# A change to a kernel

A Trainium2 kernel in Tile for eight cores. Each change is traced through the code before it is run; then its result is given, and at the end why.

## The inputs

From the reference program:

~~~python
kernel_name = 'mk_conv_attn_hybrid_d2_conv_nhwc96_b0d37e'
~~~

The reference program's inputs, by name, type and shape, before any split over the cores:

~~~text
x: bfloat16 [4, 64, 64, 96]
L0_conv_ln_gamma: bfloat16 [96]
L0_conv_ln_beta: bfloat16 [96]
L0_conv_W_in: bfloat16 [96, 4896]
L0_conv_b_in: bfloat16 [4896]
L0_conv_W_out: bfloat16 [96, 96]
L0_conv_b_out: bfloat16 [96]
L1_attn_Wqkv: bfloat16 [96, 288]
L1_attn_bqkv: bfloat16 [288]
L1_attn_Wff: bfloat16 [96, 96]
L1_attn_bff: bfloat16 [96]
L1_ffn_W1: bfloat16 [384, 96]
L1_ffn_b1: bfloat16 [384]
L1_ffn_W2: bfloat16 [96, 384]
L1_ffn_b2: bfloat16 [96]
~~~

## The kernel

This version passes the check below.

~~~python
import numpy as np
import ml_dtypes
import concourse.bass as bass
from concourse import mybir
from concourse.libnrt import get_dma_mask_from_physical, logical_to_physical_core_id
from concourse.libnrt import PhysicalAddress
BF = mybir.dt.bfloat16
F32 = mybir.dt.float32
F16 = mybir.dt.float16
U16 = mybir.dt.uint16
AL = mybir.AluOpType
AF = mybir.ActivationFunctionType
ET = mybir.EngineType
LNEXP = "natural_log_exp_and_others"
RELU = ("ADD", "ADD", "DDD", "DDD")
FIN = "DDDD"
RUN = 514
SIGMOID = "sigmoid_and_others"
NU = 24
PLAN = ((0, 2, 0, 0, 128), (2, 4, 1, 0, 128), (4, 6, 2, 0, 128), (6, 7, 3, 0, 64), (7, 8, 3, 64, 64))
ONE_BF2 = float(np.array([1, 1], ml_dtypes.bfloat16).view(np.float32)[0])
ONE_HF2 = float(np.array([1, 1], np.float16).view(np.float32)[0])
C = 96
H = 48
T = 4096
CH = 512
NCH = T // CH
NG = 4
GRP = 512
MAGIC = float(3 * 2 ** 30)
def input_shard_spec():
    return {"x": (("core_a", "core_b"), None, None, None)}
def _tables():
    bf = np.zeros((128, 128 + 144 + 96 + 96 + 64 + 96 + 64 * 12), np.float32)
    off = {}
    pos = 0
    def put(name, arr):
        nonlocal pos
        off[name] = (pos, arr.shape[0], arr.shape[1])
        bf[: arr.shape[0], pos:pos + arr.shape[1]] = arr
        pos += arr.shape[1]
    put("ident", np.eye(128, dtype=np.float32))
    ind = np.zeros((128, 144), np.float32)
    for cg in range(3):
        for p in range(128):
            ind[p, cg * 48 + cg * 16 + p // 8] = 1.0
    put("ind", ind)
    j = -1.0 / 96.0
    jhi = float(np.float32(j).astype(ml_dtypes.bfloat16))
    put("jhi", np.full((96, 96), jhi, np.float32))
    put("jlo", np.full((96, 96), j - jhi, np.float32))
    oh = np.zeros((96, 64), np.float32)
    for k in range(8):
        oh[:, k * 8 + k] = 1.0
    put("oh", oh)
    hm = np.zeros((96, 96), np.float32)
    for h in range(6):
        hm[h * 16:(h + 1) * 16, h * 16:(h + 1) * 16] = 16.0
    put("hm", hm)
    sel = np.zeros((8, 8 * 96), np.float32)
    for k in range(8):
        sel[k, k * 96:(k + 1) * 96] = 1.0
    put("sel", sel)
    f = np.zeros((96, 288), np.float32)
    f[:, 0:96] = np.eye(96) - 1.0 / 96.0
    for c in range(96):
        g = c // 3
        f[g * 3:(g + 1) * 3, 96 + c] = 1.0 / 3.0
    f[:, 192:288] = np.eye(96)
    return bf.astype(ml_dtypes.bfloat16), off, f
def kernel(tc, ins, outs):
    nc = tc.nc
    out = outs[0]
    x = ins["x"]
    tab, off, ftab = _tables()
    tab_d = nc.inline_tensor(tab, name="tab_bf")
    ftab_d = nc.inline_tensor(ftab, name="tab_f32")
    one_d = (nc.inline_tensor(np.ones((1, T), ml_dtypes.bfloat16), name="one_bf"),
             nc.inline_tensor(np.ones((1, T), np.float16), name="one_hf"))
    W_in, b_in = ins["L0_conv_W_in"], ins["L0_conv_b_in"]
    with (
        tc.sbuf_pool(name="const", bufs=1) as cp,
        tc.sbuf_pool(name="work", bufs=2) as wp,
    ):
        yo = cp.tile([H, NG * GRP], BF, name="yo")
        s1o = cp.tile([C, C], BF, name="s1o")
        gath = [cp.tile([128, 8, 384], BF, name="gath%d" % g) for g in range(NG)]
        with tc.manual_schedule():
            work = body(nc, tc, ins, out, x, tab, off, tab_d, ftab_d, one_d, W_in, b_in,
                        cp, wp, yo, s1o, gath)
            next(work)
            with tc.collective(
                replica_groups=[list(range(8))],
                shared_outs=[yo[:], s1o[:], *[g[:] for g in gath]],
                sems=6 + NG,
            ) as cc:
                try:
                    work.send(cc)
                except StopIteration:
                    pass
def peer(arm, rank):
    logical = arm.logical - arm.logical % 8 + rank
    phys = logical_to_physical_core_id(logical, arm.node_id_4)
    pa = PhysicalAddress.from_phys(phys, node_id=arm.node_id_4)
    return pa, get_dma_mask_from_physical(arm.pa.phys, phys)
def body(nc, tc, ins, out, x, tab, off, tab_d, ftab_d, one_d, W_in, b_in,
         cp, wp, yo, s1o, gath):
    nc.scalar.preload_act_table_set(LNEXP)
    ones = cp.tile([128, 512], BF, name="ones")
    nc.vector.memset(ones[:].bitcast(F32), ONE_BF2)
    tabs = cp.tile([128, tab.shape[1]], BF, name="tabs")
    nc.sync.dma_start(out=tabs[:, 0:128], in_=tab_d[:, 0:128])
    xt = cp.tile([128, 8, 4, C], BF, name="xt")
    xv = x.rearrange("b h w c -> (b h w) c").rearrange("(m p j) c -> p m j c", p=128, j=4)
    for i, eng in enumerate((nc.scalar, nc.sync, nc.scalar, nc.sync)):
        eng.dma_start(out=xt[:, 2 * i:2 * i + 2], in_=xv[:, 2 * i:2 * i + 2])
    nc.scalar.dma_start(out=tabs[:, 128:], in_=tab_d[:, 128:])
    ftabs = cp.tile([C, 288], F32, name="ftabs")
    nc.gpsimd.dma_start(out=ftabs[:], in_=ftab_d[:, :])
    gamb = cp.tile([C, 1], BF, name="gamb")
    nc.gpsimd.dma_start(out=gamb[:], in_=ins["L0_conv_ln_gamma"].rearrange("(n o) -> n o", o=1))
    betab = cp.tile([C, 1], BF, name="betab")
    nc.gpsimd.dma_start(out=betab[:], in_=ins["L0_conv_ln_beta"].rearrange("(n o) -> n o", o=1))
    def K(name):
        o, r, n = off[name]
        return tabs[0:r, o:o + n]
    ident = K("ident")
    i96 = ident[0:C, 0:C]
    hb_sp = nc.sync.partition_id() % 2
    hb_pe = nc.tensor.partition_id() % 2
    NW = 3 * H + 3 * 768
    W = cp.tile([C + 1, NW], BF, name="W")
    Wn = cp.tile([128, NW], F16, name="Wn")
    nc.vector.memset(Wn[C:128, :].bitcast(F32), 0.0)
    b_in2 = b_in.rearrange("(o n) -> o n", o=1)
    big_in = W_in[:, 3 * C:].rearrange("c (k n) -> c k n", k=3)
    big_b = b_in2[:, 3 * C:].rearrange("c (k n) -> c k n", k=3)
    for base, dst in ((2 * C, 0), (0, H)):
        nc.sync.dma_start(out=W[0:C, dst:dst + H], in_=W_in[:, bass.ds(hb_sp * H + base, H)])
        nc.sync.dma_start(out=W[C:C + 1, dst:dst + H], in_=b_in2[:, bass.ds(hb_sp * H + base, H)])
    Wv = W[:, 3 * H:].rearrange("c (k n) -> c k n", k=3)
    nc.sync.dma_start(out=Wv[0:C], in_=big_in[:, :, bass.ds(hb_sp * 768, 768)])
    nc.sync.dma_start(out=Wv[C:C + 1], in_=big_b[:, :, bass.ds(hb_sp * 768, 768)])
    nc.sync.dma_start(out=W[0:C, 2 * H:3 * H], in_=W_in[:, bass.ds(hb_sp * H + C, H)])
    nc.sync.dma_start(out=W[C:C + 1, 2 * H:3 * H], in_=b_in2[:, bass.ds(hb_sp * H + C, H)])
    AO, BO, CO = 3 * H, 3 * H + 768, 3 * H + 1536
    xT = cp.tile([128, T], BF, name="xT")
    xn = cp.tile([128, T], F16, name="xn")
    nc.vector.memset(xT[C:128, :].bitcast(F32), ONE_BF2)
    ua = cp.tile([128, NG * GRP], BF, name="ua")
    w1 = cp.tile([128, 3, C], BF, name="w1")
    nc.gpsimd.dma_start(out=w1[:], in_=ins["L1_ffn_W1"].rearrange("(b p) c -> p b c", p=128))
    w2 = cp.tile([C, 384], BF, name="w2")
    nc.gpsimd.dma_start(out=w2[:], in_=ins["L1_ffn_W2"][:, :])
    b1 = cp.tile([128, 3, 1], BF, name="b1")
    nc.gpsimd.dma_start(out=b1[:], in_=ins["L1_ffn_b1"].rearrange("(b p o) -> p b o", p=128, o=1))
    b2 = cp.tile([128, C], BF, name="b2")
    nc.gpsimd.dma_start(out=b2[:], in_=ins["L1_ffn_b2"].rearrange("(o n) -> o n", o=1).to_broadcast([128, C]))
    Ib = cp.tile([128, C], BF, name="Ib")
    nc.vector.memset(Ib[C:128, :], 0.0)
    nc.gpsimd.dma_start(out=Ib[0:C, :], in_=tab_d[0:C, 0:C])
    nc.gpsimd.dma_start(out=Ib[C:C + 1, :], in_=ins["L0_conv_b_out"].rearrange("(o n) -> o n", o=1))
    Wqkv = cp.tile([128, 288], BF, name="Wqkv")
    nc.vector.memset(Wqkv[C:128, :], 0.0)
    nc.gpsimd.dma_start(out=Wqkv[0:C, :], in_=ins["L1_attn_Wqkv"][:, :])
    nc.gpsimd.dma_start(out=Wqkv[C:C + 1, :], in_=ins["L1_attn_bqkv"].rearrange("(o n) -> o n", o=1))
    Wff = cp.tile([C, C], BF, name="Wff")
    nc.gpsimd.dma_start(out=Wff[:], in_=ins["L1_attn_Wff"][:, :])
    bff = cp.tile([1, C], BF, name="bff")
    nc.gpsimd.dma_start(out=bff[:], in_=ins["L1_attn_bff"].rearrange("(o n) -> o n", o=1))
    nc.gpsimd.memset(xn[C:128, :].bitcast(F32), ONE_HF2)
    nc.gpsimd.memset(ua[C:128, :].bitcast(F32), ONE_BF2)
    for g in gath:
        nc.gpsimd.memset(g[:].rearrange("p a b -> p (a b)").bitcast(F32), 0.0)
    cc = yield
    Wo = cp.tile([H, 2, C], BF, name="Wo")
    nc.sync.dma_start(out=Wo[:, 0, :], in_=ins["L0_conv_W_out"][bass.ds(hb_sp * H, H), :])
    nc.sync.dma_start(out=Wo[:, 1, :], in_=ins["L0_conv_W_out"][bass.ds(H - hb_sp * H, H), :])
    eps = cp.tile([128, 2], F32, name="eps")
    nc.vector.memset(eps[:, 0:1], 1e-5)
    nc.vector.memset(eps[:, 1:2], 1e-3)
    du = cp.tile([C, T + 1], F16, name="du")
    nc.vector.memset(du[:, 0:1], 0.0)
    gd = cp.tile([H, T], F16, name="gd")
    ysb = [cp.tile([H, 2, 4 * p[4]], BF, name="ysb%d" % i) for i, p in enumerate(PLAN)]
    xo = cp.tile([128, NG * GRP], BF, name="xo")
    t_tok = cp.tile([128, NG, 4, C], F32, name="t_tok")
    u_tok = [cp.tile([128, PLAN[i][4] // 32, C + 1], BF, name="u_tok%d" % i) for i in range(len(PLAN))]
    for u in u_tok:
        nc.gpsimd.memset(u[:, :, C:C + 1], 1.0)
    M = cp.tile([128, C], BF, name="M")
    nc.vector.memset(M[C:128, :], 0.0)
    W1T = cp.tile([C, 3, 128], F16, name="W1T")
    W2T = cp.tile([128, 3, C], F16, name="W2T")
    b1f = cp.tile([128, 3], F32, name="b1f")
    b2h = cp.tile([128, C], F16, name="b2h")
    WqT = cp.tile([C, C + 1], BF, name="WqT")
    s1 = cp.tile([C, C], BF, name="s1")
    n1 = cp.tile([C, C], BF, name="n1")
    e97 = cp.tile([1, C + 1], BF, name="e97")
    nc.vector.memset(e97[:], 0.0)
    nc.vector.memset(e97[:, C:C + 1], 1.0)
    def q_mul(ap16):
        u = ap16.bitcast(U16)
        nc.vector.tensor_scalar(u, u, MAGIC, MAGIC, AL.add, AL.subtract)
    def moments(src, name):
        n = src.shape[1]
        bs = wp.tile([128, n, 6], F32, name=name + "b")
        mv = wp.tile([128, n, 2], F32, name=name + "m")
        for q in range(n):
            nc.vector.bn_stats(bs[:, q, :], src[:, q, :])
        for q in range(n):
            nc.vector.bn_aggr(mv[:, q, :], bs[:, q, :])
        return mv
    def rstd(mv, name):
        n = mv.shape[1]
        lv = wp.tile([128, n], F32, name=name + "l")
        nc.scalar.activation(lv[:], mv[:, :, 1], AF.Ln, bias=eps[:, 0:1])
        r = wp.tile([128, n], F32, name=name + "r")
        nc.scalar.activation(r[:], lv[:], AF.Exp, scale=-0.5)
        return r
    def center(dst, src, mv, r, eng=nc.vector):
        for q in range(src.shape[1]):
            eng.tensor_scalar(dst[:, q, :], src[:, q, :], mv[:, q, 0:1], r[:, q:q + 1], AL.subtract, AL.mult)
    a_t = [cp.tile([128, 2 * RUN], F16, name="a_t%d" % i) for i in range(2)]
    gb_t = [[cp.tile([128, CH + 2 * RUN], BF, name="gb_t%d%d" % (i, j)) for j in range(2)] for i in range(3)]
    for t in a_t:
        for o in (0, RUN):
            nc.vector.memset(t[:, o:o + 2], 0.0)
    for t in gb_t:
        for o in (CH, CH + RUN):
            nc.vector.memset(t[0][:, o:o + 2], 0.0)
    idh = cp.tile([128, 128], F16, name="idh")
    nc.gpsimd.tensor_copy(idh[:], ident)
    Gs = cp.tile([C + 1, C + 1], F16, name="Gs")
    Hs = cp.tile([C + 1, C], BF, name="Hs")
    with (
        tc.psum_pool(name="psb", bufs=2) as psb,
        tc.psum_pool(name="psm", bufs=1) as psm,
    ):
        scan_phase(**{k: v for k, v in locals().items()})
    with tc.psum_pool(name="pst", bufs=1) as pst:
        tail_phase(**{k: v for k, v in locals().items() if k not in ("psb", "psm")})
def scan_phase(nc, tc, cc, ins, cp, wp, psb, psm, yo, s1o, xt, K, ident, i96, hb_pe, W, AO, BO, CO,
               gamb, betab, Wn, NW, Wo, Ib, Wqkv, Wff, bff, w1, w2, b1, b2, eps, ones, xT, xn, ua, du, gd, ysb, xo, t_tok, u_tok,
               M, W1T, W2T, b1f, b2h, WqT, s1, n1, e97, q_mul, moments, rstd, center, Gs, Hs, ftabs, hb_sp, a_t, gb_t, **_):
    def big(shape, dt, name):
        return psb.tile(shape, dt, name=name, tag="big")
    def misc(shape, name, dt=F32):
        return psm.tile(shape, dt, name=name, tag="misc", bufs=2)
    def warm(n):
        p = misc([128, CH], "warm")
        for _ in range(n):
            nc.tensor.matmul(p[:], ones[:, 0:128], ones[:], start=True, stop=True)
    fold = cp.tile([C + 1, C + 1], F16, name="fold")
    gamf = cp.tile([C, 1], F32, name="gamf")
    nc.vector.memset(fold[C:C + 1, :], 0.0)
    nc.vector.memset(fold[C:C + 1, C:C + 1], 1.0)
    sv = cp.tile([C, 1], F32, name="sv")
    cen = cp.tile([128, C], F16, name="cen")
    nc.vector.memset(cen[C:128, :], 0.0)
    nc.vector.tensor_copy(cen[0:C, :], ftabs[:, 0:96])
    nc.vector.tensor_copy(gamf[:], gamb[:])
    nc.vector.tensor_scalar(fold[0:C, 0:C], ftabs[:, 0:96], gamf[:], None, AL.mult)
    nc.vector.tensor_copy(fold[0:C, C:C + 1], betab[:])
    warm(7)
    bst = cp.tile([C, 8, 6], F32, name="bst")
    for m in range(8):
        tp = big([C, 4, 128], BF, "tp") if m % 2 else misc([C, 4, 128], "tp", BF)
        for j in range(4):
            nc.tensor.transpose(tp[:, j, :], xt[:, m, j, :], ident)
        nc.vector.bn_stats(bst[:, m, :], tp[:].rearrange("c j p -> c (j p)"))
        nc.scalar.copy(xT[0:C, m * CH:(m + 1) * CH].rearrange("c (p j) -> c j p", j=4), tp[:])
    nc.sync.dma_start(out=xo[:].rearrange("c (k h w) -> c k h w", h=1, w=256),
                      in_=xT[:].rearrange("c (k h w) -> c k h w", h=2, w=256)[:, :, bass.ds(hb_sp, 1), :])
    folded = []
    def fold_mm(i):
        e0, e1 = i * CH, min(NW, (i + 1) * CH)
        q = misc([C + 1, CH], "wfold") if i % 3 < 2 else psm.tile([C + 1, CH], F32, name="wfy", tag="y", bufs=1)
        nc.tensor.matmul(q[:, 0:e1 - e0], fold[:], W[:, e0:e1], start=True, stop=True)
        folded.append((Wn[0:C + 1, e0:e1], q[:, 0:e1 - e0]))
    st = cp.tile([C, 8], F32, name="st")
    gs = psm.tile([C, 2], F32, name="gs", tag="kv", bufs=1)
    fold_mm(0)
    warm(4)
    nc.scalar.copy(*folded[0])
    nc.vector.bn_aggr(st[:, 0:2], bst[:].rearrange("c a b -> c (a b)"))
    nc.vector.scalar_tensor_tensor(st[:, 1:2], st[:, 0:1], st[:, 0:1], st[:, 1:2], AL.mult, AL.add)
    nc.tensor.matmul(gs[:], ftabs[:, 96:192], st[:, 0:2], start=True, stop=True)
    nc.vector.tensor_copy(st[:, 2:4], gs[:])
    nc.vector.scalar_tensor_tensor(st[:, 4:5], st[:, 2:3], st[:, 2:3], st[:, 3:4], AL.mult, AL.subtract)
    nc.scalar.activation(st[:, 5:6], st[:, 4:5], AF.Ln, bias=eps[0:C, 0:1], scale=-1.0)
    nc.scalar.activation(sv[:], st[:, 5:6], AF.Exp, scale=-0.5)
    for i in (1, 2):
        fold_mm(i)
    warm(5)
    nc.vector.tensor_copy(*folded[1])
    for i in range(4):
        sl = slice(2 * i * CH, (2 * i + 2) * CH)
        nc.vector.tensor_scalar(xn[0:C, sl], xT[0:C, sl], st[:, 2:3], sv[:], AL.subtract, AL.mult)
    sel = K("sel").rearrange("p (a b) -> p a b", a=8)
    oh = K("oh").rearrange("p (a b) -> p a b", a=8)
    vs = psm.tile([8, CH], F32, name="vs", tag="kv", bufs=1)
    sqs = []
    def square_sum(i):
        for j in range(2):
            m = 2 * i + j
            nc.tensor.matmul(vs[:], oh[:, m, :], sqs[i][:, j, :], start=(m == 0), stop=(m == 7))
    for i in range(4):
        zp = big([C, 2, CH], F32, "zp")
        for j in range(2):
            m = 2 * i + j
            nc.tensor.matmul(zp[:, j, :], cen[:], xn[:, m * CH:(m + 1) * CH], start=True, stop=True)
        sq = wp.tile([C, 2, CH], BF, name="sq", tag="cgp", bufs=5)
        if i == 2:
            zs = wp.tile([C, 2, CH], F16, name="zs", tag="pas", bufs=4)
            nc.vector.tensor_copy(zs[:], zp[:])
            nc.vector.tensor_tensor(sq[:], zs[:], zs[:], AL.mult)
        else:
            nc.scalar.activation(sq[:], zp[:], AF.Square)
        sqs.append(sq)
        if i == 1:
            nc.vector.tensor_copy(*folded[2])
            fold_mm(3)
            warm(1)
        elif i == 2:
            fold_mm(4)
        if i:
            square_sum(i - 1)
    warm(1)
    square_sum(3)
    warm(6)
    lv = wp.tile([8, CH], F32, name="lv", bufs=1)
    nc.scalar.activation(lv[:], vs[:], AF.Ln, bias=eps[0:8, 1:2], scale=1.0 / 96.0)
    rf = wp.tile([8, CH], F16, name="rf", bufs=1)
    nc.scalar.activation(rf[:], lv[:], AF.Exp, scale=-0.5)
    nc.scalar.preload_act_table_set(SIGMOID)
    nc.vector.tensor_copy(*folded[3])
    nc.vector.tensor_copy(*folded[4])
    w1h = cp.tile([128, 3, C], F16, name="w1h")
    w1b = cp.tile([128, 3, C], BF, name="w1b")
    w2h = cp.tile([C, 384], F16, name="w2h")
    w2b = cp.tile([C, 384], BF, name="w2b")
    b1h = cp.tile([128, 3], F16, name="b1h")
    for h_, o_ in ((w1h[:], w1[:]), (w2h[:], w2[:]), (b1h[:], b1[:, :, 0]), (b2h[:], b2[:])):
        nc.vector.tensor_copy(h_, o_)
    for h_ in (w1h, w2h, b1h, b2h):
        q_mul(h_[:])
    nc.vector.tensor_copy(w1b[:], w1h[:])
    nc.vector.tensor_copy(w2b[:], w2h[:])
    nc.vector.tensor_copy(b1f[:], b1h[:])
    def weights(b):
        tp = misc([C, 128], "tw1", BF)
        nc.tensor.transpose(tp[:], w1b[:, b, :], ident)
        tp2 = misc([128, C], "tw2", BF)
        nc.tensor.transpose(tp2[:], w2b[:, b * 128:(b + 1) * 128], i96)
        yield
        nc.scalar.copy(W1T[:, b, :], tp[:])
        nc.scalar.copy(W2T[:, b, :], tp2[:])
    def wq():
        tq = misc([C, C + 1], "tq", BF)
        nc.tensor.transpose(tq[:], Wqkv[0:C + 1, 0:C], ident[0:C + 1, 0:C + 1])
        yield
        nc.scalar.copy(WqT[:], tq[:])
    def scale(m):
        sl = slice(m * CH, (m + 1) * CH)
        rb = misc([C, CH], "rb") if m % 4 not in (2, 3) else psm.tile([C, CH], F32, name="rb", tag=("y", "kv")[m % 4 - 2], bufs=1)
        nc.tensor.matmul(rb[:], sel[:, m, :], rf[:], start=True, stop=True)
        yield
        nc.vector.tensor_tensor(xn[0:C, sl], xn[0:C, sl], rb[:], AL.mult)
    def delta(m):
        sl = slice(m * CH, (m + 1) * CH)
        dup = misc([C, CH], "dup")
        nc.tensor.matmul(dup[:], Wn[:, 0:C], xn[:, sl], start=True, stop=True)
        yield
        nc.scalar.copy(du[:, m * CH + 1:(m + 1) * CH + 1], dup[:])
    def gate(m):
        sl = slice(m * CH, (m + 1) * CH)
        gp = misc([H, CH], "gp")
        nc.tensor.matmul(gp[:], Wn[:, C:C + H], xn[:, sl], start=True, stop=True)
        yield
        gsb[m] = wp.tile([H, CH], F16, name="gsb", bufs=4)
        nc.scalar.activation(gsb[m][:], gp[:], AF.Sigmoid)
    def gate_mul(m):
        yield
        sl = slice(m * CH, (m + 1) * CH)
        nc.vector.tensor_tensor(gd[:, sl], gsb[m][:], du[0:H, m * CH + 1:(m + 1) * CH + 1], AL.mult)
    rows, gsb = {}, {}
    def spread(m):
        yield
        c0 = m * CH
        dbc = wp.tile([128, 3, CH], F16, name="dbc")
        ubc = wp.tile([128, 3, CH], F16, name="ubc")
        for cg in range(3):
            nc.sync.dma_start(out=dbc[:, cg, :],
                              in_=du[cg * 16:(cg + 1) * 16, c0:c0 + CH].rearrange("(a o) t -> a o t", o=1).to_broadcast([16, 8, CH]))
            nc.sync.dma_start(out=ubc[:, cg, :],
                              in_=du[H + cg * 16:H + (cg + 1) * 16, c0 + 1:c0 + 1 + CH].rearrange("(a o) t -> a o t", o=1).to_broadcast([16, 8, CH]))
        rows[m] = dbc, ubc
    ind = K("ind").rearrange("p (a b) -> p a b", a=3)
    a_s, b_s, c_s, g_, cg_, yp_ = ({} for _ in range(6))
    groups = ((AO, "pa", a_s, 4), (BO, "pb", b_s, 4), (CO, "pc", c_s, 6))
    def proj(k, which):
        m, cg = divmod(k, 3)
        c0 = m * CH
        for base, name, dst, bufs in groups[which]:
            p = big([128, 2, CH], F32, name)
            for sh in range(2):
                o = base + cg * 256 + sh
                nc.tensor.matmul(p[:, sh, :], Wn[:, o:o + 255:2], xn[:, c0:c0 + CH], start=True, stop=True)
            dst[k] = wp.tile([128, 2, CH], F16, name=name + "s", bufs=bufs)
            nc.scalar.copy(dst[k][:], p[:])
    def runs(t):
        return t.rearrange("p (a b) -> p a b", b=RUN)[:, :, 2:RUN]
    def mul_a(k):
        m, cg = divmod(k, 3)
        nc.vector.tensor_tensor(runs(a_t[k % 2][:]), a_s.pop(k)[:], rows[m][0][:, cg:cg + 1, :].to_broadcast([128, 2, CH]), AL.mult)
    def mul_b(k, eng=nc.gpsimd):
        m, cg = divmod(k, 3)
        eng.tensor_tensor(runs(gb_t[cg][m % 2][:, CH:]), b_s.pop(k)[:], rows[m][1][:, cg:cg + 1, :].to_broadcast([128, 2, CH]), AL.mult)
    def scan(k, lo=0, hi=2):
        m, cg = divmod(k, 3)
        src, dst = gb_t[cg][m % 2], gb_t[cg][(m + 1) % 2]
        g_[k] = runs(dst[:, 0:2 * RUN])
        i, j = lo * RUN + 1, hi * RUN
        nc.vector.tensor_tensor_scan(dst[:, i:j], a_t[k % 2][:, i:j], src[:, CH + i:CH + j], 0.0, AL.mult, AL.add)
    def mul_c(k, sh=None):
        if sh is not None:
            if sh == 0:
                cg_[k] = wp.tile([128, 2, CH], BF, name="cgp", bufs=5)
            nc.vector.tensor_tensor(cg_[k][:, sh, :], c_s[k][:, sh, :], g_[k][:, sh, :], AL.mult)
            return
        cg_[k] = wp.tile([128, 2, CH], BF, name="cgp", bufs=5)
        eng = nc.vector if k % 3 == 0 or k == 4 or k >= NU - 4 else nc.gpsimd
        eng.tensor_tensor(cg_[k][:], c_s.pop(k)[:], g_[k], AL.mult)
    def total(k):
        m, cg = divmod(k, 3)
        if cg == 0:
            yp_[m] = psm.tile([H, CH], F32, name="yp", tag="y", bufs=1)
        for sh in range(2):
            nc.tensor.matmul(yp_[m][:], ind[:, cg, :], cg_[k][:, sh, :],
                             start=(cg == 0 and sh == 0), stop=(cg == 2 and sh == 1))
    def finish(m):
        c0 = m * CH
        i = next(i for i, p in enumerate(PLAN) if p[0] <= m < p[1])
        o = (m - PLAN[i][0]) * 256
        nc.vector.tensor_tensor(ysb[i][:, :, o:o + 256],
                                yp_[m][:].rearrange("c (h w) -> c h w", h=2),
                                gd[:, c0:c0 + CH].rearrange("c (h w) -> c h w", h=2), AL.mult)
    def send(i):
        yield
        k0, k1 = PLAN[i][0:2]
        for arm in tc.SwitchCoreId([ET.Pool], n=128):
            r = arm.logical % 8
            pa, mask = peer(arm, r ^ 1)
            cc.remote_dma(yo[:, k0 * 256:k1 * 256], ysb[i][:, 1 - r % 2, :], remote_sem=cc.sems[i],
                          pid=pa.pnc, routing_id=pa.rid, dma_engine_mask=mask)
    def arrive(i):
        yield
        k0, k1 = PLAN[i][0:2]
        cc.wait_inc(cc.sems[i], 16, acquire=[yo[:, k0 * 256:k1 * 256]])
    gram = [None]
    parts = {}
    def post_sum(i):
        k0, k1, grp, p0, rows = PLAN[i]
        n = rows // 32
        tp = parts[i, "tp"] = misc([128, n, C], "tps")
        for q in range(n):
            c0, c1 = k0 * 256 + q, k1 * 256
            nc.tensor.matmul(tp[:, q, :], xo[:, c0:c1:n], Ib[:], start=(q == 0), stop=False)
            nc.tensor.matmul(tp[:, q, :], ysb[i][:, bass.ds(hb_pe, 1), q::n], Wo[:, 0, :], start=False, stop=False)
        for q in range(n):
            c0, c1 = k0 * 256 + q, k1 * 256
            nc.tensor.matmul(tp[:, q, :], yo[:, c0:c1:n], Wo[:, 1, :], start=False, stop=(q == n - 1))
        yield
        if i == 4:
            parts[i, "mv"] = moments(tp, "pu%d" % n)
        if n == 4:
            nc.scalar.copy(t_tok[:, grp], tp[:])
            parts[i, "tp"] = t_tok[:, grp]
        else:
            th = wp.tile([128, n, C], F32, name="th")
            nc.scalar.copy(th[:], tp[:])
            if i < 4:
                parts[i, "tp"] = th
            nc.sync.dma_start(out=t_tok[p0:p0 + rows, grp].rearrange("p (e q) c -> p e (q c)", e=2),
                              in_=th[:].rearrange("p q c -> p (q c)"))
    def post_mom(i):
        yield
        parts[i, "mv"] = moments(parts[i, "tp"], "pu%d" % (PLAN[i][4] // 32))
    def post_rstd(i):
        yield
        parts[i, "r"] = rstd(parts[i, "mv"], "pu%d" % (PLAN[i][4] // 32))
    def post_norm(i):
        yield
        center(u_tok[i][:, :, 0:C], parts[i, "tp"], parts[i, "mv"], parts[i, "r"])
    def post_bias(i):
        yield
        mv, r = parts[i, "mv"], parts[i, "r"]
        parts[i, "b"] = b = wp.tile([128, 4], F32, name="nmr")
        nc.vector.scalar_tensor_tensor(b[:], mv[:, :, 0], -1.0, r[:], AL.mult, AL.mult)
    def post_scale(i):
        yield
        for q in range(4):
            nc.scalar.activation(u_tok[i][:, q, 0:C], parts[i, "tp"][:, q, :], AF.Identity,
                                 bias=parts[i, "b"][:, q:q + 1], scale=parts[i, "r"][:, q:q + 1])
    def post_gram(i):
        if gram[0] is None:
            gram[0] = psm.tile([C + 1, C + 1], F32, name="gram", tag="kv", bufs=1)
        n = PLAN[i][4] // 32
        for q in range(n):
            nc.tensor.matmul(gram[0][:], u_tok[i][:, q, :], u_tok[i][:, q, :],
                             start=(i == 0 and q == 0), stop=(i == len(PLAN) - 1 and q == n - 1))
        yield
    def post_turn(i):
        grp, p0, n = PLAN[i][2:]
        ut = misc([C, n // 32, 128], "ut", BF) if i < 3 else big([C, n // 32, 128], BF, "ut")
        for q in range(n // 32):
            nc.tensor.transpose(ut[:, q, :], u_tok[i][:, q, 0:C], ident)
        yield
        dst = ua[0:C, grp * GRP:(grp + 1) * GRP].rearrange("c (q p) -> c q p", q=4)
        if n == 128:
            nc.scalar.copy(dst, ut[:])
        else:
            for e in range(2):
                nc.scalar.copy(dst[:, 2 * e:2 * e + 2, p0:p0 + n], ut[:, :, e::2])
    jobs = {}
    def at(slot, fn, *args):
        jobs.setdefault(slot, []).append((fn, args))
    def table():
        yield
        nc.scalar.preload_act_table_set(LNEXP)
    for m in range(2, 8):
        at(2 * m - 3, delta, m)
        at(3 * m - 3, spread, m)
    for m, slot in enumerate((2, 3, 4, 6, 8, 9, 10, 11)):
        at(slot, gate, m)
        at(max(slot + 2, 2 * m - 1), gate_mul, m)
    at(13, table)
    for b in range(3):
        at((13, 14, 19)[b], weights, b)
    at(18, wq)
    early = (send, arrive, post_sum, post_mom, post_rstd, post_bias, post_scale, post_gram, post_turn)
    late = (send, arrive, post_sum, post_mom, post_rstd, post_norm, post_gram, post_turn)
    last_ = (send, arrive, post_sum, post_rstd, post_norm, post_gram)
    for i, slots in enumerate(((10, 11, 12, 13, 14, 15, 16, 17, 18), (15, 16, 17, 18, 19, 20, 21, 22, 22),
                               (20, 21, 22, 23, 24, 24, 26, 27), (22, 22, 24, 24, 25, 25, 26), (23, 24, 25, 26, 27, 28))):
        early_late = early if i < 2 else late if i < 4 else last_
        for s, fn in zip(slots, early_late):
            at(s, fn, i)
    def run(fn, *args):
        for _ in fn(*args):
            pass
    heads = [scale(m) for m in range(8)]
    for m in (0, 1):
        next(heads[m])
    next(heads[0], None)
    run(delta, 0)
    for m in (2, 3):
        next(heads[m])
    for m in (1, 2, 3):
        next(heads[m], None)
    run(spread, 0)
    proj(0, slice(0, 2))
    next(heads[4])
    next(heads[4], None)
    run(delta, 1)
    run(spread, 1)
    proj(0, slice(2, 3))
    proj(1, slice(0, 2))
    for m in (6, 7, 5):
        next(heads[m])
    proj(1, slice(2, 3))
    proj(2, slice(0, 3))
    mul_a(0)
    mul_b(0, nc.vector)
    last = max(jobs)
    sums = {}
    for j in range(NU - 2):
        sums.setdefault(min(j + (4 if j < 13 else 3), max(j + 2, NU - 2)), []).append(j)
    NEED = {"weights": 2}
    NEED.update(dict.fromkeys(("gate_mul", "post_bias", "post_mom", "post_scale", "spread", "send", "arrive", "post_rstd", "post_norm", "post_gram", "table"), 0))
    held = []
    for k in range(last + 1):
        if k + 3 < NU:
            proj(k + 3, slice(0, 1))
        for job in held:
            next(job, None)
        held = []
        for j in sums.get(k, ()):
            total(j)
        if k + 3 < NU:
            proj(k + 3, slice(1, 3))
        now = []
        for fn, args in jobs.get(k, ()):
            need = NEED.get(fn.__name__, 1)
            while now and sum(n for _, n in now) + need > 2:
                next(now.pop(0)[0], None)
            job = fn(*args)
            next(job, None)
            now.append((job, need))
        if k == NU - 1:
            scan(k, 0, 1)
        elif k < NU:
            scan(k)
        if k < 2:
            for m in ((6, 7), (5,))[k]:
                next(heads[m], None)
        if k + 1 < NU:
            mul_b(k + 1, nc.gpsimd)
            mul_a(k + 1)
        if k == NU - 1:
            mul_c(k - 1)
            total(k - 1)
            mul_c(k, 0)
        if k == NU - 1:
            scan(k, 1, 2)
        if 0 <= k - 1 < NU - 2:
            mul_c(k - 1)
        for j in sums.get(k, ()):
            if j % 3 == 2:
                finish(j // 3)
        if k == NU - 1:
            mul_c(k, 1)
            total(k)
            finish(7)
        for job, need in now:
            if need and k < NU - 3:
                held.append(job)
            else:
                next(job, None)
    nc.scalar.mul(Gs[:], gram[0][:], 1.0 / 64.0)
    hp = misc([C + 1, C], "hp")
    nc.tensor.matmul(hp[:], Gs[:], Wqkv[0:C + 1, C:2 * C], start=True, stop=True)
    nc.scalar.copy(Hs[:], hp[:])
    sp = misc([C, C], "sp")
    nc.tensor.matmul(sp[:], Wqkv[0:C + 1, 2 * C:3 * C], Hs[:], start=True, stop=True)
    nc.vector.tensor_tensor(s1[:], sp[:], K("hm"), AL.mult)
    for arm in tc.SwitchCoreId([ET.Pool], n=128):
        pa, mask = peer(arm, (arm.logical % 8) ^ 1)
        cc.remote_dma(s1o[:], s1[:], remote_sem=cc.sems[5], pid=pa.pnc, routing_id=pa.rid, dma_engine_mask=mask)
    for i in (3, 4):
        run(post_turn, i)
    cc.wait_inc(cc.sems[5], 16, acquire=[s1o[:]])
    n1p = misc([C, C], "n1p")
    nc.tensor.matmul(n1p[:], s1[:], Wff[:], start=True, stop=False)
    nc.tensor.matmul(n1p[:], s1o[:], Wff[:], start=False, stop=True)
    nc.vector.tensor_copy(n1[:], n1p[:])
    mp = misc([C + 1, C], "mp")
    nc.tensor.matmul(mp[:], e97[:], bff[:], start=True, stop=False)
    nc.tensor.matmul(mp[:], WqT[:], n1[:], start=False, stop=True)
    nc.vector.tensor_copy(M[0:C + 1, :], mp[:])
def tail_phase(nc, tc, cc, out, cp, wp, pst, gath, t_tok, ua, M, W1T, W2T, b1f, b2h, idh,
               q_mul, moments, rstd, center, **_):
    ov = out.rearrange("b h w c -> b (h w c)").rearrange("b (k h q e) -> b k h q e", k=8, h=2, q=64)
    def group(grp):
        hold = {}
        def t2p():
            t2p = hold["t2p"] = pst.tile([128, 4, C], F32, name="t2p", bufs=2)
            for q in range(4):
                o = grp * GRP + q * 128
                nc.tensor.matmul(t2p[:, q, :], ua[:, o:o + 128], M[:], start=True, stop=True)
        def t2():
            t2 = hold["t2"] = wp.tile([128, 4, C], F32, name="t2", tag="pcs", bufs=6)
            nc.vector.tensor_tensor(t2[:], hold["t2p"][:], t_tok[:, grp], AL.add)
        def bn():
            hold["mv"] = moments(hold["t2"], "fu")
        def ln():
            hold["r"] = rstd(hold["mv"], "fu")
        def cen():
            xk = hold["xk"] = wp.tile([128, 4, C], F16, name="xk", tag="pas", bufs=4)
            center(xk, hold["t2"], hold["mv"], hold["r"])
            q_mul(xk[:])
        def xp():
            xp = hold["xp"] = pst.tile([C, 4, 128], F16, name="xp")
            for q in range(4):
                nc.tensor.transpose(xp[:, q, :], hold["xk"][:, q, :], idh[:])
        def xq():
            hold["xq"] = wp.tile([C, GRP], F16, name="xq", tag="gsb", bufs=4)
            nc.scalar.copy(hold["xq"][:].rearrange("c (q p) -> c q p", q=4), hold["xp"][:])
            hold["h1"] = wp.tile([128, 3, GRP], F16, name="h1", tag="ubc")
            hold["h2"] = wp.tile([128, 3, GRP], F16, name="h2", tag="dbc")
        def hp(b):
            hold["hp", b] = pst.tile([128, GRP], F32, name="hp", bufs=3)
            nc.tensor.matmul(hold["hp", b][:], W1T[:, b, :], hold["xq"][:], start=True, stop=True)
        def h1(b):
            nc.scalar.copy(hold["h1"][:, b, :], hold["hp", b][:])
        def relu(b):
            h1, h2 = hold["h1"], hold["h2"]
            where = RELU[grp][b]
            if where == "A":
                nc.scalar.activation(h2[:, b, :], h1[:, b, :], AF.Relu, bias=b1f[:, b:b + 1])
            else:
                eng = nc.vector if where == "D" else nc.gpsimd
                eng.tensor_scalar(h2[:, b, :], h1[:, b, :], b1f[:, b:b + 1], 0.0, AL.add, AL.max)
        def qh():
            q_mul(hold["h2"][:])
        def yq():
            yq = hold["yq"] = pst.tile([128, 4, C], F32, name="yq", bufs=2)
            for q in range(4):
                for b in range(3):
                    nc.tensor.matmul(yq[:, q, :], hold["h2"][:, b, q * 128:(q + 1) * 128], W2T[:, b, :],
                                     start=(b == 0), stop=(b == 2))
        def y1():
            hold["y1"] = wp.tile([128, 4, C], F16, name="y1", tag="pbs", bufs=4)
            nc.scalar.copy(hold["y1"][:], hold["yq"][:])
        def fin():
            y2 = wp.tile([128, 4, C], F16, name="y2", tag="cgp", bufs=5)
            eng = nc.vector if FIN[grp] == "D" else nc.gpsimd
            eng.tensor_tensor(y2[:], hold["y1"][:], b2h[:, None, :].to_broadcast([128, 4, C]), AL.add)
            fin = gath[grp][:, 0, :]
            eng.tensor_tensor(fin.rearrange("p (a b) -> p a b", a=4), hold["t2"][:], y2[:], AL.add)
        return {f.__name__: f for f in (t2p, t2, bn, ln, cen, xp, xq, hp, h1, relu, qh, yq, y1, fin)}
    def ship(grp):
        sem = cc.sems[6 + grp]
        for arm in tc.SwitchCoreId([ET.Pool], n=128):
            r = arm.logical % 8
            if r == 0:
                cnt = 0
                for s in range(1, 8):
                    ps = logical_to_physical_core_id(arm.logical + s, arm.node_id_4)
                    cnt += bin(get_dma_mask_from_physical(ps, arm.pa.phys)).count("1")
                cc.wait_inc(sem, cnt, acquire=[gath[grp][:]])
            else:
                pa, mask = peer(arm, 0)
                cc.remote_dma(gath[grp][:, r, :], gath[grp][:, 0, :], remote_sem=sem,
                              pid=pa.pnc, routing_id=pa.rid, dma_engine_mask=mask)
        for kk in range(2):
            for h in range(2):
                nc.sync.dma_start(out=ov[:, 2 * grp + kk, h].rearrange("b q e -> q b e"),
                                  in_=gath[grp][kk * 64:(kk + 1) * 64, h:8:2, :])
    stages = [group(grp) for grp in range(NG)]
    order = ("0t2p 1t2p 0t2 0bn 2t2p 2t2 0ln 1t2 0cen 3t2p 1bn 0xp 0xq 2bn 1ln 0hp1 0hp0 1cen 0h11 0hp2 0h10 "
             "0h12 0relu1 1xp 3t2 2ln 0relu2 1xq 2cen 0relu0 1hp0 1hp2 1h10 3bn 2xp 1h12 1hp1 2xq 0qh 3ln "
             "1relu2 0yq 1h11 3cen 1relu0 2hp1 0y1 2hp0 1relu1 2h11 1qh 3xp 2h10 0fin 2hp2 3xq 1yq 2h12 "
             "2relu0 2relu1 3hp0 2relu2 1y1 2qh 3hp1 3h10 1fin 3hp2 3h11 2yq 3h12 3relu0 3relu1 3relu2 2y1 "
             "3qh 2fin 3yq 3y1 3fin")
    for task in order.split():
        grp, name = int(task[0]), task[1:]
        if name[:-1] in ("hp", "h1", "relu"):
            stages[grp][name[:-1]](int(name[-1]))
        else:
            stages[grp][name]()
        if name == "fin":
            ship(grp)
~~~

## The check

Each version is built for the chip and then run in the instruction-level simulator with its race detector on. The run must end, and the outputs must be finite and agree with the reference within bounds. A version can fail by a data race, a semaphore race, a deadlock, NaN or inf, wrong values, a read of memory that it has not written, or a refusal by the build. The simulator fills memory that was never written with NaN and refuses most reads of bytes that still belong to an earlier tile. Tile gives a tile its slot at its first write; tiles of one tag take their slots in the order in which the code first writes them, while other ready work may be reordered; a deadlock over slots is found when the kernel is built.

## Change 1, to the kernel above

~~~diff
--- before.py
+++ after.py
@@ -544,7 +544,7 @@
     late = (send, arrive, post_sum, post_mom, post_rstd, post_norm, post_gram, post_turn)
     last_ = (send, arrive, post_sum, post_rstd, post_norm, post_gram)
     for i, slots in enumerate(((10, 11, 12, 13, 14, 15, 16, 17, 18), (15, 16, 17, 18, 19, 20, 21, 22, 22),
-                               (20, 21, 22, 23, 24, 24, 26, 27), (22, 22, 24, 24, 25, 25, 26), (23, 24, 25, 26, 27, 28))):
+                               (20, 21, 22, 23, 25, 26, 27), (22, 22, 24, 25, 25, 26, 27), (23, 24, 24, 25, 26, 27))):
         early_late = early if i < 2 else late if i < 4 else last_
         for s, fn in zip(slots, early_late):
             at(s, fn, i)
@@ -650,6 +650,7 @@
     nc.tensor.matmul(mp[:], e97[:], bff[:], start=True, stop=False)
     nc.tensor.matmul(mp[:], WqT[:], n1[:], start=False, stop=True)
     nc.vector.tensor_copy(M[0:C + 1, :], mp[:])
+    run(post_turn, 2)
 def tail_phase(nc, tc, cc, out, cp, wp, pst, gath, t_tok, ua, M, W1T, W2T, b1f, b2h, idh,
                q_mul, moments, rstd, center, **_):
     ov = out.rearrange("b h w c -> b (h w c)").rearrange("b (k h q e) -> b k h q e", k=8, h=2, q=64)
~~~

### Trace

1. Hunk 1 changes slot tuples.
   - `i=2` goes from eight entries to seven, `(20,21,22,23,25,26,27)`.
   - `i=3` becomes `(22,22,24,25,25,26,27)`.
   - `i=4` becomes `(23,24,24,25,26,27)`.
   - Touched: `yo`, `ysb`, `u_tok`, the `gram` bank (tag "kv"), "misc" PSUM slots, `cc.sems[2..4]`.
   - Hunk 2 adds `run(post_turn, 2)` after the copy into `M`. Touched: a "misc" tile and `ua[0:C, 1024:1536]`.

2. Pairing for `i=2`. `late` has eight functions and `zip` stops at seven slots: send 20, arrive 21, post_sum 22, post_mom 23, post_rstd 25, post_norm 26, post_gram 27. Is the turn lost? `run(post_turn, 2)` supplies it once. It reads `u_tok[2]`, written by the norm at 26. It writes `ua` before `tail_phase` reads it in `t2p`. Closed.

3. That turn takes `misc(...)` because `i < 3`, giving 4*128 bf16 = 1024 bytes per partition, within one bank. "misc" has two buffers. The preceding users `n1p` and `mp` are each read by a copy already written above it, so neither slot waits on a later instruction. Transposes write bf16 in aligned runs of 128, which the Trainium skill's PSUM page allows. Closed.

4. Gram order. At slot 27 the jobs are added in order of `i`: gram(2), gram(3), gram(4). `start` is true only for `i == 0` (slot 17) and `stop` only for `i == 4`, which is still last. The three norms run their second halves at the end of slot 26, as `k < NU - 3` is false there. The `u_tok` tiles are therefore written before slot 27. `last` falls from 28 to 27, and no job is left beyond it. Closed.

5. Rstd and moments. At slot 25 the list is post_rstd(2), post_mom(3), post_rstd(3), post_rstd(4). All yield first and have need 0, so they finish in that order at the end of the slot. mom(3) precedes rstd(3). For `i=4`, `parts[4,"mv"]` comes from the second half of post_sum(4), at the end of slot 24. Tag "pu2m" holds two tiles, for 4 and then 3, matching its two buffers. `parts[4,"tp"]` stays a misc tile until norm(4) at 26, and no other misc tile is first written in slots 25 or 26. Closed.

6. Sends. `finish(6)` runs in `k=22`: `j=20` gives min(23, max(22,22)) = 22. `finish(7)` runs in `k=23`. Send(3) and send(4) act after their yield, at the end of slots 22 and 23, after those writes. Arrive(3) acts at the end of 22, and post_sum(3) reads at 24. Closed for `i=3`.

7. Slot 24 for `i=4`: does the wait precede the read? The jobs are post_sum(3), arrive(4), post_sum(4).
   - post_sum(3): need 1, `next` issues its matmuls, `now` sums to 1.
   - arrive(4): need 0, and `next(job, None)` runs only to its leading `yield`, so `cc.wait_inc(cc.sems[4], 16, acquire=[yo[:, 1792:2048]])` is not issued.
   - post_sum(4): need 1, and the test `sum(n for _, n in now) + need > 2` is 1 + 0 + 1 = 2, so false. Nothing is popped.
   - `next` then runs post_sum(4) up to its yield, including `nc.tensor.matmul(tp[:, q, :], yo[:, c0:c1:n], Wo[:, 1, :], ...)` for q = 0, 1.
   - Only at the end of the slot does the final loop advance arrive(4).

8. Could another wait cover columns 1792:2048? The acquires of arrive(0..3) end at 7*256 = 1792, and each has its own semaphore. The peer's `cc.remote_dma` into 1792:2048 signals only `cc.sems[4]`. The wait comes after the read in the code under `tc.manual_schedule()`, so Tile can order only the wait behind the matmul, never the matmul behind the arrival. The old slots 24 and 25 put the wait one pass earlier.

9. Timing. The two `yo` matmuls follow the `ysb[4]` matmuls and need only the local `finish(7)`. The peer's DMA needs its own `finish(7)` plus about 2 us of fixed cost, as the Trainium skill's DMA page states. The read therefore most likely meets bytes not yet written, filled with NaN, and the remote write then lands on bytes read with no order between the two. The skill makes the full completion count the only evidence of landing.

10. Weighing: the fault in step 7 holds on every schedule. The read of `yo` and the peer's write to it are unordered on all cores. It can show as a data race, or as NaN or an unwritten read if such a check acts sooner. The missing order is the root and the race detector is on, so a race is the forecast, with the NaN forms as the near alternatives.

Verdict before the run: it fails with a data race (chance of passing: 4 in 100).

### Result

The version failed with a data race.

~~~text
concourse.bass_interp.WorkerRaceCondition: Worker process crashed during simulation: 3 (exit code 1), 4 (exit code 1), 7 (exit code 1), 8 (exit code 1)
Worker 4 raised bass_rust.RaceCondition: Multi-core race on yo_100: prior op issued by core 2, current op issued by core 3 (detected on core 3)
READ(yo_100) without proper synchronization with prior op WRITE(yo_100) that updates collective_4_88 to 16, but this READ only waited on collective_4_88 >= 0.
Prior Instruction I-1778 :  PL RemoteDMAHostgenTriggerAnt wait:S[monotonic_255]>=R[Pool_monotonic_255_cnt] out=[dt.bfloat16@yo_100_set+1792:[[2048, 48], [1, 256]]] in=[dt.bfloat16@ysb4_186_set+256:[[512, 48], [1, 256]]] local_sem_update=SyncUpdate(sync_type='semaphore', id=132, ant_name='DMAHOSTGEN1_88', update_mode='sem-add-imm', update_value=16, update_reg=None) dma_engine_masks=[65535] alu_ops=[0] n_srcs=[1] n_dsts=[1] dst_core_ids=[7] dst_routing_ids=[0] dst_write_sems=[105] dst_write_sem_names=['collective_4_88'] src_core_ids=[256] src_read_sems=[256] src_read_sem_names=['']  layer=timed_ [cut]
Current Instruction I-3735 :  PE Ldweights in=[dt.bfloat16@yo_100_set+1792:[[2048, 48], [2, 128]]] tile_size=(64, 128) tile_position=(0, 0)  layer=timed_kernel
Prior Instruction Traceback:
File "kernel.py", line 98, in kernel
work.send(cc)
File "kernel.py", line 241, in body
scan_phase(**{k: v for k, v in locals().items()})
File "kernel.py", line 631, in scan_phase
next(job, None)
File "kernel.py", line 456, in send
cc.remote_dma(yo[:, k0 * 256:k1 * 256], ysb[i][:, 1 - r % 2, :], remote_sem=cc.sems[i],
~~~

## Trying a fix

Step 7 found it. Core 2's send of `ysb4_186` writes `yo_100` from column 1792 and raises `collective_4_88`, which is `cc.sems[4]`; core 3's `PE Ldweights` of 128 columns there waited only for 0. The tuple for `i=4` must declare `arrive` in a pass before `post_sum`.

~~~diff
--- before.py
+++ after.py
@@ -545,5 +545,5 @@
     last_ = (send, arrive, post_sum, post_rstd, post_norm, post_gram)
     for i, slots in enumerate(((10, 11, 12, 13, 14, 15, 16, 17, 18), (15, 16, 17, 18, 19, 20, 21, 22, 22),
-                               (20, 21, 22, 23, 25, 26, 27), (22, 22, 24, 25, 25, 26, 27), (23, 24, 24, 25, 26, 27))):
+                               (20, 21, 22, 23, 25, 26, 27), (22, 22, 24, 25, 25, 26, 27), (23, 23, 24, 25, 26, 27))):
         early_late = early if i < 2 else late if i < 4 else last_
         for s, fn in zip(slots, early_late):
~~~

At the end of slot 23 `send(4)` and then `arrive(4)` finish, as slot 22 already does for `i=3`, so the matmuls of slot 24 wait for 16. The declaration holds no engine, and the peer's send needs only its own `finish(7)`, so no cycle arises. Slot 24 still takes both "misc" buffers, one freed by the copy into `th`, the other by `post_norm(4)`. A hidden fault in the moved grams or in the late turn is the remaining risk, and it looks small. Chance of passing: 91 in 100.

The patched version passed the check.

The run confirms that, with `arrive(4)` one pass earlier, the build and the race detector accept the version; it was not run on a chip. The patch cures the fault: the reads now wait for the peer's count. It keeps both hunks of the change and adds only the order that the data need. Moving `post_sum(4)` to slot 25, with `arrive(4)` left at 24, would also put the declaration first, but was not tried.

## Why change 1 failed

The deciding rule is a settled fact about the builder: `cc.wait_inc` as called here executes nothing, and this core's accesses of its `acquire=` buffers wait for the count only if they are emitted after it. The reads were emitted before it, so they got no wait. The first kernel was protected by its slots 24 and 25 for this pair.

On a chip this is harm too: the message shows a PE load with no effective wait, the printed code orders it against the peer's send in no other way, and the DMA page makes only the full count proof of landing. Stale `yo` bytes would give wrong sums (not run).

The trace in hindsight. Step 7 decided it, with the job order and the need sum of 2 traced correctly.

Step 8 speaks loosely of "the wait": `cc.wait_inc` as called here executes nothing; the reads precede the declaration.

Step 9 is false for this run in "the remote write then lands on bytes read": the message lists the WRITE as the prior op and the READ as the current one. Its guess that the read meets unwritten bytes is likewise not what was reported.

The result settles step 10's doubt between a race and NaN. The patched version passed, so no second fault was hidden behind this one in the check.

To carry over. When slots of a generator schedule are moved, check for each job which half runs before its `yield`: the `cc.wait_inc` half must be traced before the first read of its acquired columns, so when the read stands before the reader's `yield`, an arrive may share a slot with its reader only if the need loop pops the arrive, and so runs its second half, before the reader's first half.
